# A change to a kernel

A Trainium2 kernel in raw Bass. Each change is traced through the code before it is run; then its result is given, and at the end why.

## The inputs

From the reference program:

~~~python
kernel_name = 'mk_hybrid_d1_jaxref_r8_9f1d19'
~~~

The reference program's inputs, by name, type and shape:

~~~text
L0_attn_a_x: float32 [4, 512, 256]
L0_attn_a_Wq: float32 [256, 256]
L0_attn_a_bq: float32 [256]
L0_attn_a_Wk: float32 [256, 256]
L0_attn_a_bk: float32 [256]
L0_attn_a_Wv: float32 [256, 256]
L0_attn_a_bv: float32 [256]
L0_attn_a_Wo: float32 [256, 256]
L0_attn_a_bo: float32 [256]
L0_attn_b_Wv: float32 [256, 256]
L0_attn_b_Wg: float32 [256, 256]
L0_attn_b_bg: float32 [256]
L0_attn_b_Wq: float32 [256, 256]
L0_attn_b_bq: float32 [256]
L0_attn_b_Wo: float32 [256, 256]
L0_ffn_W1: float32 [1024, 256]
L0_ffn_W2: float32 [256, 1024]
L0_ffn_W3: float32 [1024, 256]
~~~

## The kernel

This version passes the check below. Parts that the changes do not touch are left out, as marked.

~~~python
from contextlib import ExitStack
import concourse.bass as bass
from concourse import mybir
F32 = mybir.dt.float32
F32R = mybir.dt.float32r
ALU = mybir.AluOpType
ACT = mybir.ActivationFunctionType
AX = mybir.AxisListType
P = 128
BATCH, SEQ, D = 4, 512, 256
HEADS, HD = 16, 16
HID = 1024
TT = SEQ // P
KD = D // P
GROUPS = 4
GH = HEADS // GROUPS
# ... lines 17 to 23 stand in the diff
EPS = 1e-5
DECAY = 0.95
MSCALE = float((1.0 - DECAY) ** 0.5)
QI, KI = 0, 1
def build(nc, x, wq, wk, wv, wo, bqk_d, bv, bo, mv_, mg, mq, bgq_d, mo, w1, w2, w3, ident_d, had_d, out):
    ctx = ExitStack()
    with ctx:
        def sb(name, shape, dt=F32):
            return ctx.enter_context(nc.sbuf_tensor(name, shape, dt))
        def sem(name):
            return ctx.enter_context(nc.semaphore(name))
        X = sb("X", [P, BATCH * TT, D])
        XNs = sb("XNs", [P, TT, D])
        xf = sb("xf", [P, KD, SEQ])
        xTh = sb("xTh", [P, 2, KD, SEQ], F32R)
        xTl = sb("xTl", [P, 2, KD, SEQ], F32R)
        ring = sb("ring", [P, GROUPS, 2, GH, SEQ], F32R)
        PR = sb("PR", [P, 8, SEQ])
        Vp = sb("Vp", [P, TT, HEADS, 2 * HD])
        vst = sb("vst", [P, TT, D])
        qf = sb("qf", [P, 2, SEQ])
        qh = sb("qh", [P, 2, SEQ], F32R)
        ql = sb("ql", [P, 2, SEQ], F32R)
        OT = sb("OT", [P, SEQ // 32, 32])
        OTn = sb("OTn", [P, SEQ // 32, 32])
        AOf = sb("AOf", [P, SEQ])
        AOh = sb("AOh", [P, GROUPS, SEQ], F32R)
        AOl = sb("AOl", [P, GROUPS, SEQ], F32R)
        WAh = sb("WAh", [P, 3, KD, D], F32R)
        WAl = sb("WAl", [P, 3, KD, D], F32R)
        WOh = sb("WOh", [P, GROUPS, D], F32R)
        WOl = sb("WOl", [P, GROUPS, D], F32R)
        bqk = sb("bqk", [P, 4])
        bgq = sb("bgq", [P, 4])
        bvt = sb("bvt", [P, D])
        bot = sb("bot", [P, D])
        ident = sb("ident", [P, P])
        had = sb("had", [P, P])
# ... lines 62 to 73 left out
        credit = sb("credit", [P, 1])
        PS = ctx.enter_context(nc.psum_tensor("PS", [P, 8, SEQ], F32))
# ... lines 76 to 96 stand in the diff
            sem(n) for n in ("s1_ready", "max_done", "mh_done", "ml_done", "mt_ready", "mscr_out"))
        mrow_in = [sem(f"mrow_in{g}") for g in range(GROUPS)]
# ... lines 99 to 105 stand in the diff
            sem(n) for n in ("bg_ready", "bq_ready", "bv_ready", "bsg_done", "bsq_done", "bst2_done", "scan_done",
                             "load_done", "lh_done", "ll_done"))
        out_done = sem("out_done")
# ... lines 109 to 121 left out
        def _(sp):
            xv = x.rearrange("b (t p) d -> b p t d", p=P)
            sp.dma_start(X[:, 0:TT, :], xv[0, :, :, :]).then_inc(x_in[0], DMA)
            for i, w in enumerate((wq, wk)):
                sp.dma_start(qf[:, i, :].rearrange("p (k n) -> p k n", k=KD),
                             w.rearrange("(k p) n -> p k n", p=P)).then_inc(wqk_in, DMA)
# ... lines 128 to 143 stand in the diff
                         .broadcast_to([MROW - QROWS, GROUPS * 2 * GH, SEQ])).then_inc(fill_in, DMA)
            sp.wait_ge(one_done, 1)
# ... lines 146 to 151 stand in the diff
                for part, t in ((0, qh), (1, ql)):
                    sp.dma_start(qscr[b, qk, part, mt, :, :, :].rearrange("r h n -> (r h) n"),
                                 t[:, n % 2, :].bitcast(F32)).then_inc(scr_out[n % 2], DMA)
            def ring_load(b, g):
                mt, h0 = g // 2, GH * (g % 2)
                for qk in (QI, KI):
                    sp.wait_ge(scr_out[qk], 2 * DMA * (2 * b + mt + 1))
                    for a in range(2):
                        dst = ring[32 * a:32 * a + 32, g, qk, :, :].rearrange("p h n -> p (h n)").bitcast(F32)
                        if qk == QI:
                            src = qscr[b, qk, a, mt, :, h0:h0 + GH, :].rearrange("r h n -> r (h n)")
                            src = src.unsqueeze(0).broadcast_to([2, HD, GH * SEQ])
                        else:
                            src = qscr[b, qk, :, mt, :, h0:h0 + GH, :].rearrange("a r h n -> a r (h n)")
                        sp.dma_start(dst, src).then_inc(ring_in[g], DMA)
            def max_rows(b, g):
                sp.wait_ge(mt_ready, 4 * b + g + 1)
                sp.dma_start(mscr[g, :, :, :].rearrange("k c n -> c k n"), mT[:, :]).then_inc(mscr_out, DMA)
                sp.wait_ge(mscr_out, DMA * (4 * b + g + 1))
                sp.dma_start(ring[MROW:MROW + 2, g, QI, :, :].rearrange("p h n -> p (h n)").bitcast(F32),
# ... lines 172 to 188 stand in the diff
            ring_load(0, 1)
            for n in range(2, 4):
                scratch_out(0, n)
# ... lines 192 to 205 stand in the diff
                if k == 1 and not first:
                    sp.wait_ge(st_ready, SLOTS * b)
                    ring_load(b, 3)
# ... lines 209 to 221 stand in the diff
            for c in range(BATCH):
                sp.wait_ge(x_done, 2 * (BATCH + 2 * BATCH + c + 1))
                sp.dma_start(ov[c, :, :, :], X[:, c * TT:(c + 1) * TT, :]).then_inc(out_done, DMA)
            sp.wait_ge(out_done, DMA * BATCH)
        @block.tensor
        def _(pe):
            def mm(dst, lhsT, rhs, start, stop):
                return nc.tensor.matmul(dst, lhsT, rhs, start=start, stop=stop, skip_group_check=True)
            def split_mm(dst, pairs, start=True, stop=True):
                n = 3 * len(pairs)
                ops = [(l, r) for ll, lh, rl, rh in pairs for l, r in ((ll, rh), (lh, rl), (lh, rh))]
                for i, (l, r) in enumerate(ops):
                    last = mm(dst, l, r, start and i == 0, stop and i == n - 1)
                return last
            def ln_transpose(L, dt, bank):
                for t in range(TT):
                    last = nc.tensor.transpose(bank[:, t * P:(t + 1) * P], XNs[:, t, dt * P:(dt + 1) * P], ident[:, :])
# ... lines 239 to 259 stand in the diff
            def out_projection(b, half, part):
                ops = [(t, g, a, w) for t in range(2) for g in range(GROUPS)
                       for a, w in ((AOl, WOh), (AOh, WOl), (AOh, WOh))]
                for i in range(6 * part, 6 * part + 6):
                    t, g, a, w = ops[i]
                    tok = (2 * half + t) * P
                    last = mm(MB[:, t * D:(t + 1) * D], a[:, g, tok:tok + P], w[:, g, :], i % 12 == 0, i % 12 == 11)
                if part == 3:
                    last.then_inc(wo_ready, 1)
# ... lines 269 to 279 left out
            def score_kq(b, k, first):
                g, i = k // 16, k % 16
                kt, j = i // GH, i % GH
# ... lines 283 to 288 left out
            def weigh_values(b, g, kt, first=False):
                s = 4 * b + g
                pe.wait_ge(exp_done, 16 * s + 4 * kt + 4)
                if kt == 0:
                    pe.wait_ge(vp_ready, s + 1)
                    if not first:
                        pe.wait_ge(ot_done, s)
                for j in range(GH):
# ... lines 297 to 326 stand in the diff
                g, i = k // 16, k % 16
                score_kq(b, k, first)
# ... lines 329 to 333 left out
                if i % 4 == 2:
                    if i > 2:
                        weigh_values(b, g, i // 4 - 1, first and g == 0)
                    elif g:
# ... lines 338 to 381 stand in the diff
                w3h, w3l = (v.rearrange("p (k n) -> p k n", k=KD) for v in parts(W_LIN))
                w2h, w2l = (v.rearrange("p (f n) -> p f n", f=FT) for v in parts(W_DOWN))
                def down(f):
                    pe.wait_ge(hl_done, FT * f0 + f + 1)
                    for t in range(TT):
                        ts = slice(t * P, (t + 1) * P)
# ... lines 388 to 392 left out
                pe.wait_ge(x_lo, 2 * (n + BATCH + 1))
                for f in range(FT):
                    fs = slice(f * P, (f + 1) * P)
                    pe.wait_ge(hf_done, FT * f0 + f + 1)
# ... lines 397 to 402 stand in the diff
                        pe.wait_ge(xns_ready, n + BATCH + 2)
                        ln_transpose(n + 1, 0, PS[:, 6, :])
                        ln_transpose(n + 1, 1, PS[:, 7, :])
                down(FT - 1)
            def mem_chunk(n, par):
# ... lines 408 to 410 left out
                for m in range(KD):
# ... lines 412 to 414 left out
                    for w, ready in ((1, bg_ready), (2, bq_ready), (0, bv_ready)):
                        split_mm(PS[:, 3 * m + w, :],
                                 [(wl[:, w, k, ms_], wh[:, w, k, ms_]) + xt(par, k) for k in range(KD)])\
                            .then_inc(ready, 1)
# ... lines 419 to 425 stand in the diff
                        ts = slice(t * P, (t + 1) * P)
                        last = split_mm(PS[:, 6 + t // 2, t % 2 * D:(t % 2 + 1) * D],
                                        [(AOl[:, m, ts], AOh[:, m, ts], wl[:, 3, m, :], wh[:, 3, m, :])],
# ... lines 429 to 442 stand in the diff
            for c in range(BATCH):
                ffn_chunk(2, 2 * BATCH + c, BATCH + c, c % 2, c == BATCH - 1)
        @block.scalar
# ... lines 446 to 517 stand in the diff
            windows(act, slot, tail)
            def ffn_chunk(n, f0, par, last):
                for f in range(FT):
                    act.wait_ge(g_ready, FT * f0 + f + 1)
                    nc.scalar.activation(PR[:, f % 2, :], PS[:, f % 2, :], ACT.Silu).then_inc(sg_done, 1)
                    act.wait_ge(hf_done, FT * f0 + f + 3)
# ... lines 524 to 530 stand in the diff
                    act.wait_ge(bg_ready, KD * c0 + m + 1)
                    nc.scalar.activation(PR[:, m, :], PS[:, 3 * m + 1, :], ACT.Sigmoid, bias=bgq[:, m:m + 1]).then_inc(bsg_done, 1)
                    act.wait_ge(bq_ready, KD * c0 + m + 1)
# ... lines 534 to 540 stand in the diff
                for cc in range(2):
                    ffn_chunk(2 * i + cc, 2 * i + cc, cc, False)
# ... lines 543 to 548 left out
        def _(dve):
            def pause():
                nc.vector.memset(spare[:, :], 0.0)
            def statistics(X0, n0, count, n):
                for t in range(count):
                    last = nc.vector.bn_stats(bst[:, n0 + t, :], X[:, X0 + t, :])
                last.then_inc(bst_done, 1)
                dve.wait_ge(bst_done, n)
                pause()
                for t in range(count):
                    last = nc.vector.bn_aggr(mom[:, n0 + t, :], bst[:, n0 + t, :])
                last.then_inc(mom_done, 1)
            def normalise(X0, n0, L, fresh=False):
                if not fresh:
                    dve.wait_ge(lnT_ready, 2 * L)
                for t in range(TT):
                    last = nc.vector.tensor_scalar(XNs[:, t, :], X[:, X0 + t, :], mom[:, bass.ds(n0 + t, 1), 0],
                                                   rstd[:, bass.ds(n0 + t, 1)], ALU.subtract, ALU.mult)
# ... lines 567 to 574 stand in the diff
            for i in range(3):
                dve.wait_ge(whi_done, i + 1)
                raw = xf[:, 0, :] if i == 2 else qf[:, i, :]
                lo(WAl[:, i, :, :].rearrange("p k n -> p (k n)"), raw, WAh[:, i, :, :].rearrange("p k n -> p (k n)"))\
# ... lines 579 to 590 stand in the diff
                src, dst = (PR[:, 4 * h:4 * h + 4, :].rearrange("p a n -> p (a n)")
                            .rearrange("p (m u r) -> p m u r", u=2, r=r * D) for h in (st % 2, 1 - st % 2))
                if st:
# ... lines 594 to 609 stand in the diff
                pair = kk // 2 % 2
                nc.vector.tensor_reduce(mxr[:, i - 1:i + 1], PS[:, 2 + 2 * pair:4 + 2 * pair, :], AX.X, ALU.max)\
                    .then_inc(max_done, 1)
# ... lines 613 to 628 left out
            def outputs(s, first=False):
# ... lines 630 to 635 left out
                                        rec[:, :].unsqueeze(2).broadcast_to([P, SEQ // 32, HD]), ALU.mult)\
                    .then_inc(otn_done, 1)
# ... lines 638 to 651 stand in the diff
                        if kk % 16 == 15:
                            transpose_max(4 * b + kk // 16)
                    elif not last:
                        row_max(b + 1, kk - SLOTS)
                        if kk % 16 == 15:
# ... lines 657 to 682 stand in the diff
                    nc.vector.tensor_tensor(PR[:, 2 + f % 2, :], PR[:, f % 2, :], PS[:, 2 + f % 2, :], ALU.mult)\
                        .then_inc(hf_done, 1)
                    dve.wait_ge(hh_done, FT * f0 + f + 1)
                    lo(AOl[:, f % 2, :], PR[:, 2 + f % 2, :], AOh[:, f % 2, :]).then_inc(hl_done, 1)
                    if f == 1 and not last:
                        dve.wait_ge(x_done, 2 * (n + BATCH))
                        pause()
                        prepare(n, X0)
# ... lines 691 to 696 stand in the diff
                    dve.wait_ge(y_ready, 2 * n + half + 1)
                    v = X[:, bass.ds(c4 + 2 * half, 2), :].rearrange("p t n -> p (t n)")
                    nc.vector.tensor_tensor(v, v, PS[:, bank + half, :], ALU.add).then_inc(x_done, 1)
            def mem_chunk(n, c4, X0):
# ... lines 701 to 704 left out
                for m in range(KD):
# ... lines 706 to 721 left out
                    lo(AOl[:, m, :], store, AOh[:, m, :]).then_inc(ll_done, 1)
                add_output(n, c4, 6)
            def following(i, cc):
# ... lines 725 to 731 stand in the diff
            for c in range(BATCH):
                ffn_chunk(2 * BATCH + c, BATCH + c, TT * c, TT * ((c + 1) % BATCH), c == BATCH - 1)
        @block.gpsimd
        def _(pool):
# ... lines 736 to 742 left out
            def lo(dst, src, h):
                return nc.gpsimd.tensor_tensor(dst, src, h.bitcast(F32), ALU.subtract)
            def x_lo_part(L, dt, par):
                pool.wait_ge(x_hi, 2 * L + dt + 1)
                lo(xTl[:, par, dt, :], xf[:, dt, :], xTh[:, par, dt, :]).then_inc(x_lo, 1)
            def qk_lo_part(b, n):
                pool.wait_ge(qk_hi, 4 * b + n + 1)
                lo(ql[:, n % 2, :], qf[:, n % 2, :], qh[:, n % 2, :]).then_inc(qk_lo, 1)
            def place_values(b, g, fresh=False):
                pool.wait_ge(v_copied, 2 * b + 2)
                if not fresh:
                    pool.wait_ge(av_done, 16 * b + 4 * g - 12)
                cs = slice(g * GH * HD, (g + 1) * GH * HD)
                nc.gpsimd.tensor_tensor(Vp[:, :, GH * g:GH * (g + 1), 0:HD],
                                        vst[:, :, cs].rearrange("p t (h c) -> p t h c", c=HD),
                                        bvt[:, cs].rearrange("p (h c) -> p h c", c=HD).unsqueeze(1)
                                        .broadcast_to([P, TT, GH, HD]), ALU.add).then_inc(vp_ready, 1)
# ... lines 760 to 762 left out
            def add_bo(b):
                v = X[:, bass.ds(TT * b, TT), :]
                nc.gpsimd.tensor_tensor(v, v, bot[:, :].unsqueeze(1).broadcast_to([P, TT, D]), ALU.add).then_inc(bo_added, 1)
            nc.gpsimd.memset(mhalf[:, :], -0.5)
            nc.gpsimd.memset(eps[:, :], EPS).then_inc(pool_init, 1)
            nc.gpsimd.memset(Vp[:, :, :, HD:HD + 1], 1.0).then_inc(pool_init, 1)
# ... lines 769 to 778 stand in the diff
            reciprocal_deviation(TT, (BATCH - 1) * TT, 2)
            add_bo(0)
            def slot(b, k, first, last):
# ... lines 782 to 785 left out
                if k == 18 and not last:
                    pool.wait_ge(xns_ready, b + 2)
# ... lines 788 to 802 stand in the diff
                reciprocal_deviation(0, TT, n + 4)
# ... lines 804 to 820 left out
    bqk = np.stack([a["attn_a_bq"][order].reshape(KD, P), a["attn_a_bk"][order].reshape(KD, P)], 1).reshape(2 * KD, P).T
    bgq = np.concatenate([a["attn_b_bg"].reshape(KD, P), a["attn_b_bq"].reshape(KD, P)]).T
    had = np.ones((1, 1), np.float32)
    while had.shape[0] < P:
        had = np.block([[had, had], [had, -had]])
# ... lines 826 to 839 left out
~~~

## The check

Each version is built for the chip and then run in the instruction-level simulator with its race detector on. The run must end, and the outputs must be finite and agree with the reference within bounds. A version can fail by a data race, a semaphore race, a deadlock, NaN or inf, wrong values, a read of memory that it has not written, or a refusal by the build. The simulator fills memory that was never written with NaN and refuses most reads of bytes that still belong to an earlier tile.

## Change 1, to the kernel above

~~~diff
--- before.py
+++ after.py
@@ -17,7 +17,12 @@
 FT = HID // P
 SLOTS = GROUPS * TT * GH
 AHEAD = 24
-TURN = 17
+TURN = 18
+OUT_PE, OUT_ADD = (8, 13), (12, 17)
+LN_PE = (20, 22)
+QK_PE, QK_OUT, RING_IN = (25, 29, 33, 37), (29, 33, 37, 41), (34, 38, 49)
+V_PE, V_PLACE = (41, 45), (48, 49, 57)
+SPLIT_AT = (31, 33, 35, 37, 42, 44, 46, 48, 57, 59, 61, 63)
 QROWS = 4 * HD
 MROW = 96
 DMA = 16
@@ -76,21 +81,24 @@
         OB, MB = PS[:, 6, :], PS[:, 7, :]
         qscr = nc.dram_tensor("qk_scratch", [BATCH, 2, 2, 2, HD, HEADS // 2, SEQ], F32, kind="Internal").ap()
         mscr = nc.dram_tensor("max_scratch", [GROUPS, 2 * GH * TT, P // 32, 32], F32, kind="Internal").ap()
-        wscr = nc.dram_tensor("weight_scratch", [4, P, 2, KD * HID], F32, kind="Internal").ap()
+        wscr = nc.dram_tensor("weight_scratch", [4, P, KD * HID], F32, kind="Internal").ap()
         W_UP, W_LIN, W_DOWN, W_MEM = range(4)
         def parts(slot):
             v = ring[:, slot, :, :, :].rearrange("p a h n -> p a (h n)")
             return v[:, 0, :], v[:, 1, :]
+        def quarter(slot, i):
+            return tuple(v[:, i * SEQ:(i + 1) * SEQ] for v in parts(slot))
         x_in = [sem(f"x_in{b}") for b in range(BATCH)]
         wqk_in, wv_in, wo_in, bias_in, const_in = (sem(n) for n in ("wqk_in", "wv_in", "wo_in", "bias_in", "const_in"))
-        raw_in = [sem("raw_in0"), sem("raw_in1")]
-        zero_done, one_done, pool_init, fill_in, whi_done, wlo_done, had_ready, had_copied, fly_done, lhi_done, llo_done, wout = (
-            sem(n) for n in ("zero_done", "one_done", "pool_init", "fill_in", "whi_done", "wlo_done", "had_ready", "had_copied", "fly_done",
-                             "lhi_done", "llo_done", "wout"))
-        bst_done, mom_done, veps_done, rstd_done, xns_ready, lnT_ready, x_hi, x_lo = (
-            sem(n) for n in ("bst_done", "mom_done", "veps_done", "rstd_done", "xns_ready", "lnT_ready", "x_hi", "x_lo"))
-        qk_ready, qk_hi, qk_lo, v_ready, v_copied, vp_ready, bo_added = (
-            sem(n) for n in ("qk_ready", "qk_hi", "qk_lo", "v_ready", "v_copied", "vp_ready", "bo_added"))
+        w2_in = sem("w2_in")
+        zero_done, one_done, pool_init, fill_in, whi_done, wlo_done, had_ready, had_copied, fly_done = (
+            sem(n) for n in ("zero_done", "one_done", "pool_init", "fill_in", "whi_done", "wlo_done", "had_ready",
+                             "had_copied", "fly_done"))
+        bst_done, mom_done, veps_done, rstd_done, xns_ready, lnT_ready, x_f, x_hi, x_lo = (
+            sem(n) for n in ("bst_done", "mom_done", "veps_done", "rstd_done", "xns_ready", "lnT_ready", "x_f", "x_hi",
+                             "x_lo"))
+        qk_ready, qk_f, qk_hi, qk_lo, v_ready, v_copied, vp_ready, bo_added = (
+            sem(n) for n in ("qk_ready", "qk_f", "qk_hi", "qk_lo", "v_ready", "v_copied", "vp_ready", "bo_added"))
         scr_out = [sem("scr_out0"), sem("scr_out1")]
         ring_in = [sem(f"ring_in{g}") for g in range(GROUPS)]
         s1_ready, max_done, mh_done, ml_done, mt_ready, mscr_out = (
@@ -99,7 +107,9 @@
         st_ready, exp_done, av_done, ot_done, rec_done, otn_done, aof_ready, aoh_done, aol_done, wo_ready, x_done = (
             sem(n) for n in ("st_ready", "exp_done", "av_done", "ot_done", "rec_done", "otn_done", "aof_ready",
                              "aoh_done", "aol_done", "wo_ready", "x_done"))
+        scr_w = [sem(f"scr_w{g}") for g in range(4)]
         w_in = [sem(f"w_in{g}") for g in range(4)]
+        lhi_done, llo_done, mem_hi, mem_lo = (sem(n) for n in ("lhi_done", "llo_done", "mem_hi", "mem_lo"))
         g_ready, u_ready, sg_done, hf_done, hh_done, hl_done, y_ready = (
             sem(n) for n in ("g_ready", "u_ready", "sg_done", "hf_done", "hh_done", "hl_done", "y_ready"))
         bg_ready, bq_ready, bv_ready, bsg_done, bsq_done, bst2_done, scan_done, load_done, lh_done, ll_done = (
@@ -128,16 +138,14 @@
             sp.dma_start(xf[:, 0, :].rearrange("p (k n) -> p k n", k=KD),
                          wv.rearrange("(k p) n -> p k n", p=P)).then_inc(wv_in, DMA)
             sp.dma_start(ident[:, :], ident_d).then_inc(const_in, DMA)
-            sp.dma_start(had[:, :], had_d).then_inc(const_in, DMA)
+            sp.dma_start(bqk[:, :], bqk_d).then_inc(bias_in, DMA)
             sp.dma_start(PR[:, 0:4, :].rearrange("p a (u n) -> p (a u) n", n=D),
-                         w2.rearrange("(f p) n -> p f n", p=P)).then_inc(raw_in[0], DMA)
+                         w2.rearrange("(f p) n -> p f n", p=P)).then_inc(w2_in, DMA)
+            sp.dma_start(had[:, :], had_d).then_inc(w2_in, DMA)
             sp.dma_start(vst[:, :, :], wo.rearrange("g p n -> p g n")).then_inc(wo_in, DMA)
-            sp.dma_start(bqk[:, :], bqk_d).then_inc(bias_in, DMA)
-            sp.dma_start(bgq[:, :], bgq_d).then_inc(bias_in, DMA)
-            sp.dma_start(bvt[:, :], bv.partition_broadcast(P)).then_inc(bias_in, DMA)
-            sp.dma_start(bot[:, :], bo.partition_broadcast(P)).then_inc(bias_in, DMA)
-            for b in range(1, BATCH):
-                sp.dma_start(X[:, b * TT:(b + 1) * TT, :], xv[b, :, :, :]).then_inc(x_in[b], DMA)
+            sp.dma_start(bvt[:, :], bv.partition_broadcast(P)).then_inc(const_in, DMA)
+            sp.dma_start(bot[:, :], bo.partition_broadcast(P)).then_inc(const_in, DMA)
+            sp.dma_start(bgq[:, :], bgq_d).then_inc(const_in, DMA)
             sp.wait_ge(zero_done, 1)
             sp.dma_start(ring[QROWS:MROW, :, :, :, :].rearrange("p g a h n -> p (g a h) n").bitcast(F32),
                          OTn[0:MROW - QROWS, :, :].rearrange("p a c -> p (a c)").unsqueeze(1)
@@ -146,6 +154,8 @@
             for g in range(GROUPS):
                 sp.dma_start(ring[MROW:MROW + 2, g, KI, :, :].bitcast(F32),
                              AOf[0:2, :].unsqueeze(1).broadcast_to([2, GH, SEQ])).then_inc(fill_in, DMA)
+            for b in range(1, BATCH):
+                sp.dma_start(X[:, b * TT:(b + 1) * TT, :], xv[b, :, :, :]).then_inc(x_in[b], DMA)
             def scratch_out(b, n):
                 sp.wait_ge(qk_lo, 4 * b + n + 1)
                 mt, qk = n // 2, n % 2
@@ -172,17 +182,11 @@
                              mscr[g, :, :, :].rearrange("(a k) c n -> a (k c n)", a=2)).then_inc(mrow_in[g], DMA)
             def weights_in(w):
                 sp.wait_ge(st_ready, SLOTS * (BATCH - 1) + 16 * (w + 1))
-                sp.dma_start(ring[:, w, :, :, :].rearrange("p a h n -> p (a h n)").bitcast(F32),
-                             wscr[w, :, :, :].rearrange("p a n -> p (a n)")).then_inc(w_in[w], DMA)
-            def split_out(n, w):
-                sp.wait_ge(llo_done, n + 1)
-                for part, t in ((0, AOh), (1, AOl)):
-                    sp.dma_start(wscr[w, :, part, :], t[:, :, :].rearrange("p g n -> p (g n)").bitcast(F32))\
-                      .then_inc(wout, DMA)
-            def raw_load(half, j, k, src):
-                sp.dma_start(PR[:, 4 * half + j:4 * half + j + k, :].rearrange("p a n -> p (a n)")
-                             .rearrange("p (k n) -> p k n", k=KD),
-                             src.rearrange("(k p) n -> p k n", p=P)).then_inc(raw_in[half], DMA)
+                sp.wait_ge(scr_w[w], (4 if w == W_MEM else 1) * DMA)
+                sp.dma_start(parts(w)[1].bitcast(F32), wscr[w, :, :]).then_inc(w_in[w], DMA)
+            def layout(w, j, k, src):
+                sp.dma_start(wscr[w, :, j * SEQ:(j + k) * SEQ].rearrange("p (k n) -> p k n", k=KD),
+                             src.rearrange("(k p) n -> p k n", p=P)).then_inc(scr_w[w], DMA)
             for n in range(2):
                 scratch_out(0, n)
             ring_load(0, 0)
@@ -192,14 +196,11 @@
             ring_load(0, 2)
             ring_load(0, 3)
             sp.wait_ge(fly_done, 3)
-            raw_load(0, 0, 4, w1)
-            split_out(0, W_DOWN)
-            raw_load(1, 0, 4, w3)
-            split_out(1, W_UP)
-            for j, w in enumerate((mv_, mg, mq, mo)):
-                raw_load(0, j, 1, w)
-            split_out(2, W_LIN)
-            split_out(3, W_MEM)
+            sp.dma_start(wscr[W_DOWN, :, :], PR[:, 4:8, :].rearrange("p a n -> p (a n)")).then_inc(scr_w[W_DOWN], DMA)
+            layout(W_UP, 0, 4, w1)
+            layout(W_LIN, 0, 4, w3)
+            for j, src in enumerate((mv_, mg, mq, mo)):
+                layout(W_MEM, j, 1, src)
             max_rows(0, 0)
             def slot(b, k, first, last):
                 g, i = k // 16, k % 16
@@ -209,13 +210,13 @@
                 if i == 9 and not (last and g == 3):
                     max_rows(b + (g + 1) // GROUPS, (g + 1) % GROUPS)
                 if not last:
-                    if k in (27, 30, 33, 36):
-                        scratch_out(b + 1, (k - 27) // 3)
-                    if k in (33, 37, 49):
-                        g1 = (33, 37, 49).index(k)
+                    if k in QK_OUT:
+                        scratch_out(b + 1, QK_OUT.index(k))
+                    if k in RING_IN:
+                        g1 = RING_IN.index(k)
                         sp.wait_ge(st_ready, SLOTS * b + 16 * (g1 + 1))
                         ring_load(b + 1, g1)
-                elif k in (17, 33, 49):
+                elif k in (18, 33, 49):
                     weights_in(g - 1)
             windows(sp, slot, lambda b: weights_in(W_MEM))
             ov = out.rearrange("b (t p) d -> b p t d", p=P)
@@ -239,21 +240,21 @@
                 last.then_inc(lnT_ready, 1)
             def xt(par, kt):
                 return xTl[:, par, kt, :], xTh[:, par, kt, :]
-            def project_qk(b, n, part, fresh=False):
+            def project_qk(b, n, part, bank=MB):
                 w, m = n % 2, n // 2 * P
                 ops = [(lo, r, kt) for kt in range(KD) for lo, r in ((1, 1), (0, 0), (0, 1))]
                 for i in (2 * part, 2 * part + 1):
                     lo, r, kt = ops[i]
                     lhsT = (WAl if lo else WAh)[:, w, kt, m:m + P]
-                    last = mm(MB, lhsT, xt(0, kt)[r], i == 0, i == 5)
+                    last = mm(bank, lhsT, xt(0, kt)[r], i == 0, i == 5)
                 if part == 2:
                     last.then_inc(qk_ready, 1)
-            def project_v(b, half, part):
+            def project_v(b, half, part, bank=MB):
                 ops = [(t, kt, l, w) for t in range(2) for kt in range(KD) for l, w in ((0, WAh), (1, WAl), (1, WAh))]
                 for i in range(4 * part, 4 * part + 4):
                     t, kt, l, w = ops[i]
                     tok = (2 * half + t) * P
-                    last = mm(MB[:, t * D:(t + 1) * D], xt(0, kt)[l][:, tok:tok + P], w[:, 2, kt, :],
+                    last = mm(bank[:, t * D:(t + 1) * D], xt(0, kt)[l][:, tok:tok + P], w[:, 2, kt, :],
                               i % 6 == 0, i % 6 == 5)
                 if part == 2:
                     last.then_inc(v_ready, 1)
@@ -297,30 +298,26 @@
                     last = mm(OB[32 * j:32 * j + 32, :], Vp[:, kt, GH * g + j, :], PR[:, (4 * kt + j) % 8, :],
                               kt == 0, kt == TT - 1)
                 last.then_inc(av_done, 1)
-            pe.wait_ge(const_in, 2 * DMA)
-            pe.wait_ge(raw_in[0], DMA)
-            for n in range(FT // 2):
-                last = mm(PS[:, 2 + n, :], had[:, :], PR[:, n, :], True, True)
-            last.then_inc(had_ready, 1)
+            pe.wait_ge(const_in, DMA)
             pe.wait_ge(xns_ready, 1)
-            ln_transpose(0, 0, MB)
-            pe.wait_ge(x_hi, 1)
-            ln_transpose(0, 1, MB)
+            for dt in range(KD):
+                ln_transpose(0, dt, PS[:, dt, :])
             pe.wait_ge(wlo_done, 3)
             pe.wait_ge(x_lo, 2)
             for n in range(4):
-                if n:
-                    pe.wait_ge(qk_hi, n)
                 for part in range(3):
-                    project_qk(0, n, part)
-            pe.wait_ge(qk_hi, 4)
-            for part in range(3):
-                project_v(0, 0, part)
-            pe.wait_ge(v_copied, 1)
-            for part in range(3):
-                project_v(0, 1, part)
-            pe.wait_ge(fill_in, 5 * DMA)
+                    project_qk(0, n, part, PS[:, 2 + n, :])
+            pe.wait_ge(w2_in, 2 * DMA)
+            pe.wait_ge(qk_f, 2)
+            for n in range(FT // 2):
+                last = mm(PS[:, n, :], had[:, :], PR[:, n, :], True, True)
+            last.then_inc(had_ready, 1)
+            for half in range(2):
+                for part in range(3):
+                    project_v(0, half, part, PS[:, 6 + half, :])
+            pe.wait_ge(fill_in, (1 + GROUPS) * DMA)
             pe.wait_ge(had_copied, 1)
+            pe.wait_ge(v_copied, 2)
             for kk in range(AHEAD):
                 score_qk(0, kk, True)
             def slot(b, k, first, last):
@@ -338,44 +335,49 @@
                         weigh_values(b, g - 1, TT - 1)
                     elif not first:
                         weigh_values(b - 1, GROUPS - 1, TT - 1)
-                if not first and 8 <= k < 16:
-                    if k == 8:
+                if not first and (OUT_PE[0] <= k < OUT_PE[0] + 4 or OUT_PE[1] <= k < OUT_PE[1] + 4):
+                    if k == OUT_PE[0]:
                         pe.wait_ge(aol_done, 4 * b + 1)
                         pe.wait_ge(v_copied, 2 * b + 2)
-                    if k == 12:
+                    half = int(k >= OUT_PE[1])
+                    if k == OUT_PE[1]:
                         pe.wait_ge(x_done, 2 * b - 1)
-                    out_projection(b - 1, (k - 8) // 4, (k - 8) % 4)
-                if k == (24 if last else 18):
+                    out_projection(b - 1, half, k - OUT_PE[half])
+                if k == LN_PE[0] + 6 * last:
                     pe.wait_ge(xns_ready, b + 2)
                     ln_transpose(b + 1, 0, MB)
-                if k == (26 if last else 20):
-                    pe.wait_ge(x_hi, 2 * b + 3)
+                if k == LN_PE[1] + 6 * last:
+                    pe.wait_ge(x_f, 2 * b + 3)
                     ln_transpose(b + 1, 1, MB)
                 if not last:
-                    if 22 <= k < 34:
-                        n, part = (k - 22) // 3, (k - 22) % 3
-                        if k == 22:
-                            pe.wait_ge(x_hi, 2 * b + 4)
+                    for n, k0 in enumerate(QK_PE):
+                        if k == k0 and n == 0:
                             pe.wait_ge(x_lo, 2 * b + 4)
-                        elif part == 0:
-                            pe.wait_ge(qk_hi, 4 * b + 4 + n)
-                        project_qk(b + 1, n, part)
-                    if 35 <= k < 41:
-                        half, part = (k - 35) // 3, (k - 35) % 3
-                        if k == 35:
-                            pe.wait_ge(qk_hi, 4 * b + 8)
-                        if k == 38:
+                        elif k == k0:
+                            pe.wait_ge(qk_f, 4 * b + 4 + n)
+                        if k0 <= k < k0 + 3:
+                            project_qk(b + 1, n, k - k0)
+                    for half, k0 in enumerate(V_PE):
+                        if k == k0 and half == 0:
+                            pe.wait_ge(qk_f, 4 * b + 8)
+                        elif k == k0:
                             pe.wait_ge(v_copied, 2 * b + 3)
-                        project_v(b + 1, half, part)
+                        if k0 <= k < k0 + 3:
+                            project_v(b + 1, half, k - k0)
             def tail(b):
                 weigh_values(b - 1, GROUPS - 1, TT - 1)
-                pe.wait_ge(aol_done, 4 * b + 1)
-                pe.wait_ge(x_hi, 2 * b + 2)
-                for half in range(2):
-                    if half:
-                        pe.wait_ge(x_done, 2 * b - 1)
-                    for part in range(4):
-                        out_projection(b - 1, half, part)
+                pe.wait_ge(x_f, 2 * b + 2)
+                pe.wait_ge(max_done, 8 * GROUPS * b)
+                for g in range(GROUPS):
+                    if g in (0, GROUPS - 1):
+                        pe.wait_ge(aol_done, 4 * b + (g > 0))
+                    for t in range(TT):
+                        ts = slice(t * P, (t + 1) * P)
+                        last = split_mm(PS[:, (7, 5)[t // 2], t % 2 * D:(t % 2 + 1) * D],
+                                        [(AOl[:, g, ts], AOh[:, g, ts], WOl[:, g, :], WOh[:, g, :])],
+                                        g == 0 and t % 2 == 0, g == GROUPS - 1)
+                        if g == GROUPS - 1 and t % 2:
+                            last.then_inc(wo_ready, 1)
             windows(pe, slot, tail)
             def ffn_chunk(p, n, f0, par, last):
                 w1h, w1l = (v.rearrange("p (k n) -> p k n", k=KD) for v in parts(W_UP))
@@ -397,6 +399,8 @@
                     for bank, wl, wh, ready in ((f % 2, w1l, w1h, g_ready), (2 + f % 2, w3l, w3h, u_ready)):
                         split_mm(PS[:, bank, :], [(wl[:, k, fs], wh[:, k, fs]) + xt(par, k) for k in range(KD)])\
                             .then_inc(ready, 1)
+                    if f == 1:
+                        pe.wait_ge(x_done, 2 * (n + BATCH))
                     if f:
                         down(f - 1)
                     if f == 4 and not last:
@@ -419,7 +423,7 @@
                 pe.wait_ge(xns_ready, n + BATCH + 2)
                 for dt in range(KD):
                     ln_transpose(n + 1, dt, PS[:, 6 + dt, :])
-                pe.wait_ge(x_hi, 2 * (n + BATCH + 2))
+                pe.wait_ge(x_f, 2 * (n + BATCH + 2))
                 for m in range(KD):
                     pe.wait_ge(ll_done, KD * c0 + m + 1)
                     for t in range(TT):
@@ -429,14 +433,11 @@
                                         m == 0 and t % 2 == 0, m == KD - 1)
                         if m == KD - 1 and t % 2:
                             last.then_inc(y_ready, 1)
-            for w in (W_UP, W_LIN, W_DOWN):
-                pe.wait_ge(w_in[w], DMA)
+            pe.wait_ge(llo_done, 3 * 4)
             with pe.Fori(0, 2) as i:
                 for cc in range(2):
-                    if cc == 0:
-                        pe.wait_ge(x_done, 2 * BATCH)
                     ffn_chunk(0, 2 * i + cc, 2 * i + cc, cc, False)
-            pe.wait_ge(w_in[W_MEM], DMA)
+            pe.wait_ge(mem_lo, 4)
             with pe.Fori(0, 2) as i:
                 for cc in range(2):
                     mem_chunk(BATCH + 2 * i + cc, cc)
@@ -446,72 +447,84 @@
         def _(act):
             def hi(dst, src, scale=1.0):
                 return nc.scalar.activation(dst, src, ACT.Copy, scale=scale)
-            def ln_evacuate(L, dt, par, bank, fresh=False):
+            def ln_evacuate(L, dt, bank, fresh=False):
                 act.wait_ge(lnT_ready, 2 * L + dt + 1)
                 if not fresh:
                     act.wait_ge(x_lo, 2 * L - 1 + dt)
-                hi(xf[:, dt, :], bank)
-                hi(xTh[:, par, dt, :], bank).then_inc(x_hi, 1)
-            def qk_evacuate(b, n, fresh=False):
+                hi(xf[:, dt, :], bank).then_inc(x_f, 1)
+            def ln_hi(L, dt, par):
+                act.wait_ge(x_f, 2 * L + dt + 1)
+                hi(xTh[:, par, dt, :], xf[:, dt, :]).then_inc(x_hi, 1)
+            def qk_evacuate(b, n, bank=MB, fresh=False):
                 act.wait_ge(qk_ready, 4 * b + n + 1)
-                if not (fresh and n < 2):
+                if not fresh:
+                    act.wait_ge(qk_lo, 4 * b + n - 1)
+                nc.scalar.activation(qf[:, n % 2, :], bank, ACT.Identity, bias=bqk[:, n:n + 1]).then_inc(qk_f, 1)
+            def qk_split(b, n, fresh=False):
+                act.wait_ge(qk_f, 4 * b + n + 1)
+                if not fresh:
                     act.wait_ge(scr_out[n % 2], 2 * DMA * (2 * b + n // 2))
-                nc.scalar.activation(qf[:, n % 2, :], MB, ACT.Identity, bias=bqk[:, n:n + 1])
-                nc.scalar.activation(qh[:, n % 2, :], MB, ACT.Identity, bias=bqk[:, n:n + 1]).then_inc(qk_hi, 1)
-            def v_evacuate(b, half, fresh=False):
+                hi(qh[:, n % 2, :], qf[:, n % 2, :]).then_inc(qk_hi, 1)
+            def v_evacuate(b, half, bank=MB, fresh=False):
                 act.wait_ge(v_ready, 2 * b + half + 1)
                 if not fresh:
                     act.wait_ge(vp_ready, 4 * b)
-                hi(vst[:, 2 * half:2 * half + 2, :].rearrange("p t n -> p (t n)"), MB).then_inc(v_copied, 1)
+                hi(vst[:, 2 * half:2 * half + 2, :].rearrange("p t n -> p (t n)"), bank).then_inc(v_copied, 1)
             act.wait_ge(wqk_in, 2 * DMA)
             for i in range(2):
                 hi(WAh[:, i, :, :].rearrange("p k n -> p (k n)"), qf[:, i, :]).then_inc(whi_done, 1)
             act.wait_ge(wv_in, DMA)
             hi(WAh[:, 2, :, :].rearrange("p k n -> p (k n)"), xf[:, 0, :]).then_inc(whi_done, 1)
+            act.wait_ge(wlo_done, 3)
+            for dt in range(KD):
+                ln_evacuate(0, dt, PS[:, dt, :], True)
+                ln_hi(0, dt, 0)
+            act.wait_ge(bias_in, DMA)
+            for n in range(4):
+                qk_evacuate(0, n, PS[:, 2 + n, :], n < 2)
+                qk_split(0, n, n < 2)
             act.wait_ge(wo_in, DMA)
             hi(WOh[:, :, :].rearrange("p g n -> p (g n)"), vst[:, :, :].rearrange("p t n -> p (t n)")).then_inc(whi_done, 1)
             act.wait_ge(had_ready, 1)
             for n in range(FT // 2):
-                last = hi(PR[:, n, :], PS[:, 2 + n, :])
+                last = hi(PR[:, n, :], PS[:, n, :], 1.0 / HID ** 0.5)
             last.then_inc(had_copied, 1)
-            act.wait_ge(wlo_done, 3)
-            for dt in range(KD):
-                ln_evacuate(0, dt, 0, MB, True)
-            act.wait_ge(bias_in, 4 * DMA)
-            for n in range(4):
-                qk_evacuate(0, n, True)
             act.wait_ge(wlo_done, 4)
             for half in range(2):
-                v_evacuate(0, half, True)
-            def split_hi(n, half, ready, count, scale=1.0):
-                act.wait_ge(ready, count)
-                if n:
-                    act.wait_ge(wout, 2 * DMA * n)
-                hi(AOh[:, :, :].rearrange("p g n -> p (g n)"),
-                   PR[:, 4 * half:4 * half + 4, :].rearrange("p a n -> p (a n)"), scale).then_inc(lhi_done, 1)
-            split_hi(0, 1, fly_done, 3, 1.0 / HID ** 0.5)
-            split_hi(1, 0, raw_in[0], 2 * DMA)
-            split_hi(2, 1, raw_in[1], DMA)
-            split_hi(3, 0, raw_in[0], 6 * DMA)
-            act.wait_ge(llo_done, 4)
+                v_evacuate(0, half, PS[:, 6 + half, :], True)
+            act.wait_ge(fly_done, 3)
+            def w_hi(w, i):
+                if i == 0:
+                    act.wait_ge(w_in[w], DMA)
+                h, raw = quarter(w, i)
+                hi(h, raw.bitcast(F32)).then_inc(lhi_done, 1)
             def slot(b, k, first, last):
                 g, i = k // 16, k % 16
                 act.wait_ge(st_ready, SLOTS * b + k + 1)
                 if k % 4 == 0 and not (first and k < 8):
                     act.wait_ge(av_done, 16 * b + k // 4 - 1)
+                if k == 4 and first:
+                    act.wait_ge(scr_w[W_DOWN], DMA)
                 nc.scalar.activation(PR[:, k % 8, :], PS[:, k % 2, :], ACT.Exp, scale=HD ** -0.5).then_inc(exp_done, 1)
-                if k == TURN - 1 and first:
-                    act.wait_ge(wout, 8 * DMA)
                 if i == 6 and not (first and g == 0):
                     act.wait_ge(aof_ready, 4 * b + g)
                     hi(AOh[:, (g - 1) % GROUPS, :], AOf[:, :]).then_inc(aoh_done, 1)
-                if k in ((25, 27) if last else (19, 21)):
-                    ln_evacuate(b + 1, 0 if k in (19, 25) else 1, 0, MB)
+                for dt in range(KD):
+                    if k == LN_PE[dt] + 6 * last:
+                        ln_evacuate(b + 1, dt, MB)
+                    if k == LN_PE[dt] + 6 * last + 1:
+                        ln_hi(b + 1, dt, 0)
                 if not last:
-                    if k in (25, 28, 31, 34):
-                        qk_evacuate(b + 1, (k - 25) // 3)
-                    if k in (38, 41):
-                        v_evacuate(b + 1, (k - 38) // 3)
+                    for n, k0 in enumerate(QK_PE):
+                        if k == k0 + 2:
+                            qk_evacuate(b + 1, n)
+                        if k == k0 + 3:
+                            qk_split(b + 1, n)
+                    if k - 2 in V_PE:
+                        v_evacuate(b + 1, V_PE.index(k - 2))
+                elif k in SPLIT_AT:
+                    n = SPLIT_AT.index(k)
+                    w_hi(n // 4, n % 4)
             def tail(b):
                 act.wait_ge(aof_ready, 4 * b)
                 hi(AOh[:, GROUPS - 1, :], AOf[:, :]).then_inc(aoh_done, 1)
@@ -524,7 +537,8 @@
                     hi(AOh[:, f % 2, :], PR[:, 2 + f % 2, :]).then_inc(hh_done, 1)
                     if f == 5 and not last:
                         for dt in range(KD):
-                            ln_evacuate(n + BATCH + 1, dt, 1 - par, PS[:, 6 + dt, :])
+                            ln_evacuate(n + BATCH + 1, dt, PS[:, 6 + dt, :])
+                            ln_hi(n + BATCH + 1, dt, 1 - par)
             def mem_chunk(n, par):
                 c0 = n - BATCH
                 for m in range(KD):
@@ -534,7 +548,8 @@
                     nc.scalar.activation(PR[:, 2 + m, :], PS[:, 3 * m + 2, :], ACT.Sigmoid, bias=bgq[:, 2 + m:3 + m]).then_inc(bsq_done, 1)
                     if m:
                         for dt in range(KD):
-                            ln_evacuate(n + BATCH + 1, dt, 1 - par, PS[:, 6 + dt, :])
+                            ln_evacuate(n + BATCH + 1, dt, PS[:, 6 + dt, :])
+                            ln_hi(n + BATCH + 1, dt, 1 - par)
                     act.wait_ge(load_done, KD * c0 + m + 1)
                     hi(AOh[:, m, :], PR[:, 4 + m, :]).then_inc(lh_done, 1)
             with act.Fori(0, 2) as i:
@@ -567,8 +582,8 @@
                 last.then_inc(xns_ready, 1)
             def lo(dst, src, h):
                 return nc.vector.tensor_tensor(dst, src, h.bitcast(F32), ALU.subtract)
+            nc.vector.memset(AOf[:, :], 1.0).then_inc(one_done, 1)
             nc.vector.memset(OTn[:, :, :], 0.0).then_inc(zero_done, 1)
-            nc.vector.memset(AOf[:, :], 1.0).then_inc(one_done, 1)
             nc.vector.memset(decay[:, :], DECAY)
             dve.wait_ge(x_in[0], DMA)
             statistics(0, 0, TT, 1)
@@ -579,12 +594,15 @@
                     .then_inc(wlo_done, 1)
             dve.wait_ge(rstd_done, 1)
             normalise(0, 0, 0, True)
+            for dt in range(KD):
+                dve.wait_ge(x_hi, dt + 1)
+                lo(xTl[:, 0, dt, :], xf[:, dt, :], xTh[:, 0, dt, :]).then_inc(x_lo, 1)
+            for n in range(4):
+                dve.wait_ge(qk_hi, n + 1)
+                lo(ql[:, n % 2, :], qf[:, n % 2, :], qh[:, n % 2, :]).then_inc(qk_lo, 1)
             dve.wait_ge(whi_done, 4)
             lo(WOl[:, :, :].rearrange("p g n -> p (g n)"), vst[:, :, :].rearrange("p t n -> p (t n)"),
                WOh[:, :, :].rearrange("p g n -> p (g n)")).then_inc(wlo_done, 1)
-            for b in range(1, BATCH):
-                dve.wait_ge(x_in[b], DMA)
-            statistics(TT, TT, (BATCH - 1) * TT, 2)
             dve.wait_ge(had_copied, 1)
             for st in range(3):
                 r = 1 << st
@@ -594,16 +612,9 @@
                     dve.wait_ge(fly_done, st)
                 nc.vector.tensor_tensor(dst[:, :, 0, :], src[:, :, 0, :], src[:, :, 1, :], ALU.add)
                 nc.vector.tensor_tensor(dst[:, :, 1, :], src[:, :, 0, :], src[:, :, 1, :], ALU.subtract).then_inc(fly_done, 1)
-            for n, half in enumerate((1, 0, 1, 0)):
-                dve.wait_ge(lhi_done, n + 1)
-                raw = PR[:, 4 * half:4 * half + 4, :].rearrange("p a n -> p (a n)")
-                h = AOh[:, :, :].rearrange("p g n -> p (g n)")
-                dst = AOl[:, :, :].rearrange("p g n -> p (g n)")
-                if n:
-                    lo(dst, raw, h).then_inc(llo_done, 1)
-                else:
-                    nc.vector.scalar_tensor_tensor(dst, raw, 1.0 / HID ** 0.5, h.bitcast(F32), ALU.mult, ALU.subtract)\
-                        .then_inc(llo_done, 1)
+            for b in range(1, BATCH):
+                dve.wait_ge(x_in[b], DMA)
+            statistics(TT, TT, (BATCH - 1) * TT, 2)
             def row_max(b, kk):
                 g, i = kk // 16, kk % 16
                 dve.wait_ge(s1_ready, 32 * b + kk // 2 + 1)
@@ -638,14 +649,16 @@
                 dve.wait_ge(otn_done, s)
                 dve.wait_ge(aol_done, s)
                 nc.vector.transpose(AOf[:, :], OTn[:, :, :].rearrange("p a c -> p (a c)")).then_inc(aof_ready, 1)
-            def add_attention(b, half):
+            def add_attention(b, half, bank=MB):
                 dve.wait_ge(wo_ready, 2 * b + half + 1)
                 dve.wait_ge(bo_added, b + 1)
                 v = X[:, bass.ds(TT * b + 2 * half, 2), :].rearrange("p t n -> p (t n)")
-                nc.vector.tensor_tensor(v, v, MB, ALU.add).then_inc(x_done, 1)
+                nc.vector.tensor_tensor(v, v, bank, ALU.add).then_inc(x_done, 1)
             def slot(b, k, first, last):
                 g, i = k // 16, k % 16
                 kk = k + AHEAD
+                if k in OUT_ADD and not first:
+                    add_attention(b - 1, OUT_ADD.index(k))
                 if k % 2:
                     if kk < SLOTS:
                         row_max(b, kk)
@@ -657,26 +670,24 @@
                             transpose_max(4 * b + kk // 16)
                 if i == 4 and not (first and g == 0):
                     outputs(4 * b + g)
-                if k in (12, 16) and not first:
-                    add_attention(b - 1, (k - 12) // 4)
-                if k == 17:
+                if k == 18:
                     if last:
                         dve.wait_ge(x_done, 2 * b)
                         statistics(0, 0, TT, 3)
                     else:
                         normalise(TT * (b + 1), TT * (b + 1), b + 1)
-                if k == 22 and last:
+                if k == 23 and last:
                     dve.wait_ge(rstd_done, 3)
                     normalise(0, 0, BATCH)
             def tail(b):
                 outputs(4 * b)
                 for half in range(2):
-                    add_attention(b - 1, half)
+                    add_attention(b - 1, half, PS[:, (7, 5)[half], :])
             dve.wait_ge(rstd_done, 2)
             windows(dve, slot, tail)
             def prepare(n, X0):
                 statistics(X0, 0, TT, n + 4)
-            def ffn_chunk(n, f0, c4, X0, last):
+            def ffn_chunk(n, f0, c4, X0, last, split_mem=False):
                 for f in range(FT):
                     dve.wait_ge(u_ready, FT * f0 + f + 1)
                     dve.wait_ge(sg_done, FT * f0 + f + 1)
@@ -691,6 +702,13 @@
                     if f == 3 and not last:
                         dve.wait_ge(rstd_done, n + 4)
                         normalise(X0, 0, n + BATCH + 1)
+                    if split_mem and f == 5:
+                        dve.wait_ge(w_in[W_MEM], DMA)
+                        h, raw = (v[:, bass.ds(n * SEQ, SEQ)] for v in parts(W_MEM))
+                        nc.vector.tensor_copy(h, raw.bitcast(F32)).then_inc(mem_hi, 1)
+                    if split_mem and f == 6:
+                        dve.wait_ge(mem_hi, n + 1)
+                        lo(raw, raw.bitcast(F32), h).then_inc(mem_lo, 1)
                 add_output(n, c4, 4)
             def add_output(n, c4, bank):
                 for half in range(2):
@@ -725,7 +743,7 @@
                 return TT * (2 * i + 1) if cc == 0 else 2 * TT * (1 - i)
             with dve.Fori(0, 2) as i:
                 for cc in range(2):
-                    ffn_chunk(2 * i + cc, 2 * i + cc, TT * (2 * i + cc), following(i, cc), False)
+                    ffn_chunk(2 * i + cc, 2 * i + cc, TT * (2 * i + cc), following(i, cc), False, True)
             with dve.Fori(0, 2) as i:
                 for cc in range(2):
                     mem_chunk(BATCH + 2 * i + cc, TT * (2 * i + cc), following(i, cc))
@@ -769,10 +787,7 @@
             nc.gpsimd.memset(Vp[:, :, :, HD + 1:], 0.0).then_inc(hf_done, 2)
             pool.wait_ge(pool_init, 2)
             reciprocal_deviation(0, TT, 1)
-            for dt in range(KD):
-                x_lo_part(0, dt, 0)
-            for n in range(4):
-                qk_lo_part(0, n)
+            pool.wait_ge(const_in, 4 * DMA)
             for g in range(GROUPS):
                 place_values(0, g, True)
             pool.wait_ge(xns_ready, 1)
@@ -788,15 +803,21 @@
                     add_bo(b + 1)
                 if k == 18 and last:
                     reciprocal_deviation(0, TT, 3)
-                if k in ((26, 28) if last else (20, 22)):
-                    x_lo_part(b + 1, 0 if k in (20, 26) else 1, 0)
+                for dt in range(KD):
+                    if k == LN_PE[dt] + 6 * last + 1:
+                        x_lo_part(b + 1, dt, 0)
                 if k in (24, 40, 56):
                     output_lo(4 * b + k // 16, k // 16 - 1)
                 if not last:
-                    if k in (27, 29, 32, 35):
-                        qk_lo_part(b + 1, (27, 29, 32, 35).index(k))
-                    if k in (42, 43, 57):
-                        place_values(b + 1, (42, 43, 57).index(k))
+                    if k - 3 in QK_PE:
+                        qk_lo_part(b + 1, QK_PE.index(k - 3))
+                    if k in V_PLACE:
+                        place_values(b + 1, V_PLACE.index(k))
+                elif k in SPLIT_AT:
+                    n = SPLIT_AT.index(k)
+                    pool.wait_ge(lhi_done, n + 1)
+                    h, raw = quarter(n // 4, n % 4)
+                    lo(raw, raw.bitcast(F32), h).then_inc(llo_done, 1)
             nc.gpsimd.memset(credit[:, :], 0.0).then_inc(aol_done, 1)
             windows(pool, slot, lambda b: output_lo(4 * b, GROUPS - 1))
             def prepare(n, par):
~~~

### Trace

1. Hunks in order.
- Constants: TURN 17→18; slot tables OUT_PE, OUT_ADD, LN_PE, QK_PE, QK_OUT, RING_IN, V_PE, V_PLACE, SPLIT_AT.
- wscr loses its part axis. New `quarter`, w2_in, x_f, qk_f, scr_w[4], mem_hi, mem_lo; raw_in and wout are removed.
- SP: the bqk load alone stays on bias_in. had moves to w2_in beside the w2 load. ident, bvt, bot and bgq all go on const_in. X loads 1..3 move later. Weights go DRAM to DRAM into wscr, then into the KI half of a ring slot.
- PE: bank arguments; the prologue uses banks 0-7; slots are shifted; the tail projects into banks 7 and 5; the FFN waits on llo_done, and the memory chunks on mem_lo.
- ACT: evacuation is split into ln_evacuate/ln_hi and qk_evacuate/qk_split; `w_hi` is new.
- DVE: takes the first x_lo and qk_lo work, and splits the memory weights in the FFN.
- Pool: waits const_in 4*DMA, lo parts shift, and it does the in-place lo of the ring weights.

2. Do LN slots share MB safely? With b=0, PE at k=20 waits xns_ready 2. The DVE posts it from normalise at k=18, after add_attention at k=17 for later batches. `ln_evacuate` at k=20 fills xf and posts x_f 3. PE at k=22 waits x_f 2b+3 = 3 before it overwrites MB. `ln_hi` waits on x_f itself, so the same-engine read is fenced. PE k=25 waits x_lo 4, which follows x_hi and x_f for both halves. Closed by `pe.wait_ge(x_lo, 2 * b + 4)`.

3. QK for batch 1: PE parts run at k=25-27, 29-31, 33-35, 37-39. ACT evacuates at 27, 31, 35, 39 and splits at 28, 32, 36, 40. PE at k=29 waits qk_f 4b+4+1 = 5, the fifth increment, which is n=0 of batch 1. qf reuse waits qk_lo 4·1+0-1 = 3, the count at which n=2 of batch 0 is read. qh reuse waits scr_out at 2·16·2 = 64, all parity-0 stores of batch 0. V at k=41 waits qk_f 8 and at k=45 waits v_copied 3. No overlap is left in MB.

4. Can a ring_load wait be met by another store's increments? RING_IN 34 comes after stores 29 and 33 (n=0, 1) and before 37 (n=2). At 38 the mt=0 counts were already reached at 34. At 49 all four stores are issued, and scr_out[0] needs the full total. These waits are unambiguous.

5. Output projection: PE k=8-11 and 13-16, DVE adds at 12 and 17. The second half waits x_done 2b-1 at k=13. All are below TURN=18, where the prologue slots carry `first`. The body of `windows` is left out, so its turn is not visible; every last-dependent slot in the hunks is at 18 or above.

6. Prologue banks: LN uses banks 0, 1; QK uses 2-5; had uses 0-3 after `qk_f, 2`, by which ACT has passed x_f 2 and emptied banks 2 and 3. V uses 6 and 7. Scores begin after had_copied and v_copied 2; ACT evacuates banks 4 and 5 before v_copied. No bank is shared in time. For vst, v_evacuate follows wlo_done 4, so wo has been read.

7. Cycle through scr_out? ACT qk_split(0,2) waits scr_out[0] 32, SP stores after qk_lo 1, and DVE makes qk_lo after qk_hi 1. SP first waits zero_done and one_done, which DVE posts at its start. Progress holds.

8. PR: fly results end in PR[4:8], and SP stores them on scr_w[2] after fly_done 3. ACT exp k=0..3 touch PR 0..3 only; k=4 waits `scr_w[W_DOWN]`, 16. Scale 1/sqrt(HID) is applied once in the hi copy and dropped from the later split. The values agree.

9. Weights in the ring: weights_in(0) at k=18 waits st_ready 192+16, past the last read of group 0, and scr_w[0] 16. W_MEM waits 64, its four loads. ACT `w_hi` at 31 waits w_in[0], and Pool waits lhi_done n+1 before overwriting raw. Twelve pieces give llo_done 12 = 3·4. Slot 3 is split by DVE: mem_hi n+1, mem_lo 4, and PE waits 4 before mem_chunk. Each piece is read only after both halves exist.

10. Tail: bank 5 could still be under row_max. `max_done, 8*GROUPS*b` = 128 at b=4 equals 32 row maxima per batch times 4, so all are read. aol_done starts with a credit of 1: 16 covers groups 0-2, 17 covers group 3. FFN down(0) into banks 4, 5 waits x_done 8, the tail adds. Closed.

11. Now the input semaphores. w2_in has two DMAs and PE waits 2*DMA: full. bias_in has one, waited at 16: full. fill_in has five, waited at 80: full. const_in has `ident`, then `bvt`, `bot`, `bgq`, all `.then_inc(const_in, DMA)`. Pool waits 4*DMA: full. PE, however, does `pe.wait_ge(const_in, DMA)`, 16 of 64. Is ident's load the only one that can supply those 16? SP has no wait between ident and the other three; its first wait is `zero_done`, after all of them.

12. Does queue order rescue it? "DMA: Bandwidth & Descriptors" in the Trainium skill says completion is not FIFO per issuing engine, that each engine posts its own increment, and that two DMAs in flight on one semaphore can let the count pass before the first has fully landed. So eight increments of ident plus eight of bvt meet 16, or bgq alone may. PE's next instructions wait xns_ready 1 and read `ident[:, :]`. xns_ready depends on x_in[0], rstd and XNs, none of which waits for ident. Nothing else orders the ident load before the transposes.

13. Was this so before? The old const_in carried ident and had, and PE waited 2*DMA, the full count; the old bias_in was waited at 4*DMA. The partial wait is new. It is structural: the four increments are unordered on every schedule, even if timing happens to deliver ident first.

14. bgq in mem_chunk has no direct wait on ACT; Pool's const_in 64 precedes vp_ready, which PE needs, and ACT follows PE, so that is ordered. qk_lo and x_lo change incrementing engine from DVE to Pool. Pool's first qk_lo increment follows a chain through scr_out that has consumed the DVE's four, so the counts stay ordered.

15. Weighing: slots, banks and ring splitting hold up on the printed lines. The one fault is the PE wait for 16 on const_in while four unordered DMAs increment it. It would be reported as a wait that different increments can meet, with the ident read against its DMA write as the data side of the same fault. The remaining doubt is whether the detector treats DMAs of one queue as finishing in order. The forecast is a semaphore race at the first transpose wait.

Verdict before the run: it fails with a semaphore race (chance of passing: 22 in 100).

### Result

The version failed with a semaphore race.

~~~text
SemaphoreRace: PE (I-323) waits for semaphore $108 const_in >= 16, which can be met by SP (I-56) (incremented it to 16) and also by SP (I-63) (incremented it to 64): on hardware the wait may pass after either.
~~~

## Trying a fix

Step 11 found it: SP (I-56) is likely the `ident` load and SP (I-63) the last of const_in's other three, so PE (I-323) can pass 16 without `ident`. A dedicated semaphore makes the wait exact and keeps the early transposes; Pool then counts three.

~~~diff
--- before.py
+++ after.py
@@ -92,4 +92,5 @@
         wqk_in, wv_in, wo_in, bias_in, const_in = (sem(n) for n in ("wqk_in", "wv_in", "wo_in", "bias_in", "const_in"))
         w2_in = sem("w2_in")
+        ident_in = sem("ident_in")
         zero_done, one_done, pool_init, fill_in, whi_done, wlo_done, had_ready, had_copied, fly_done = (
             sem(n) for n in ("zero_done", "one_done", "pool_init", "fill_in", "whi_done", "wlo_done", "had_ready",
@@ -138,5 +139,5 @@
             sp.dma_start(xf[:, 0, :].rearrange("p (k n) -> p k n", k=KD),
                          wv.rearrange("(k p) n -> p k n", p=P)).then_inc(wv_in, DMA)
-            sp.dma_start(ident[:, :], ident_d).then_inc(const_in, DMA)
+            sp.dma_start(ident[:, :], ident_d).then_inc(ident_in, DMA)
             sp.dma_start(bqk[:, :], bqk_d).then_inc(bias_in, DMA)
             sp.dma_start(PR[:, 0:4, :].rearrange("p a (u n) -> p (a u) n", n=D),
@@ -299,5 +300,5 @@
                               kt == 0, kt == TT - 1)
                 last.then_inc(av_done, 1)
-            pe.wait_ge(const_in, DMA)
+            pe.wait_ge(ident_in, DMA)
             pe.wait_ge(xns_ready, 1)
             for dt in range(KD):
@@ -788,5 +789,5 @@
             pool.wait_ge(pool_init, 2)
             reciprocal_deviation(0, TT, 1)
-            pool.wait_ge(const_in, 4 * DMA)
+            pool.wait_ge(const_in, 3 * DMA)
             for g in range(GROUPS):
                 place_values(0, g, True)
~~~

Only the `ident` load increments `ident_in`, so 16 is its full count. The loads of `bvt`, `bot` and `bgq` give `const_in` exactly the 48 that Pool awaits. The change costs one more semaphore. A left-out wait on `const_in` for 64 would deadlock, but none is likely. The larger risk is a second fault in the rearranged slots or the weight splitting, hidden so far by the first message. Chance of passing: 77 in 100.

The patched version passed the check.

The pass confirms that 16 on `ident_in` and 48 on `const_in` are full counts, and that no second fault showed in the simulator; the patched version was not run on a chip. The patch cures the fault. It costs one more semaphore and gives up no overlap of the change: before its first transposes PE still does not wait for `bvt`, `bot` or `bgq`. The printed lines show no further place to mend. The try said itself that it guessed at left-out waits on `const_in`.

## Why change 1 failed

The deciding rule is given by the message and by the Trainium skill's "DMA: Bandwidth & Descriptors": loads from one issuing engine need not complete in issue order, and loads in flight together can jointly fill a threshold. Before the change, PE's wait for `2 * DMA` covered both loads on `const_in`. A chip could be harmed: `xns_ready` does not depend on `ident`, so a transpose could read `ident` before all of it has landed (not run).

The trace in hindsight. The forecast of a semaphore race was right. Steps 11 and 12 decided it and hold, and step 13 correctly found the full wait in the passing kernel. One detail of step 1 is loose: `wscr[W_DOWN]` is filled from `PR[:, 4:8, :]` in SBUF, as step 8 has it, and not from DRAM. Step 5 left the body of `windows` open because it is not printed. The result settles the doubt in step 15: the checker does not take DMAs of one issuing engine as finishing in order. The pass of the patched version, which keeps the slots, banks and ring splitting, agrees in the simulator with the closures of steps 2 to 10.

To carry over. When a change regroups DMA loads on semaphores, total the increments of each semaphore and compare every wait with the sum that can be in flight. A wait for only the first load of several needs a semaphore of its own, even if all are issued from one engine, unless the other loads' increments are ordered after that wait or after the first load's completion.
